# A change to a kernel

A Trainium2 kernel in Tile. Each change is traced through the code before it is run; then its result is given, and at the end why.

## The inputs

From the reference program:

~~~python
kernel_name = 'mk_seq_preln_d2_jaxref_r8_b7c2e4'
~~~

The reference program's inputs, by name, type and shape:

~~~text
L0_attn_x: float32 [8, 1024, 128]
L0_attn_Wq: float32 [256, 128]
L0_attn_Wkv_down: float32 [64, 128]
L0_attn_Wk_up: float32 [256, 64]
L0_attn_Wv_up: float32 [256, 64]
L0_attn_Wo: float32 [128, 256]
L0_ffn_gate_w: float32 [14, 128]
L0_ffn_w1: float32 [14, 128, 256]
L0_ffn_b1: float32 [14, 256]
L0_ffn_w2: float32 [14, 256, 128]
L0_ffn_b2: float32 [14, 128]
L1_attn_Wq: float32 [128, 128]
L1_attn_Wk: float32 [128, 128]
L1_attn_Wv: float32 [128, 128]
L1_attn_Wo: float32 [128, 128]
L1_ffn_router_w: float32 [8, 128]
L1_ffn_W1: float32 [8, 128, 512]
L1_ffn_b1: float32 [8, 512]
L1_ffn_W2: float32 [8, 512, 128]
L1_ffn_b2: float32 [8, 128]
~~~

## The kernel

This version passes the check below. Parts that the changes do not touch are left out, as marked.

~~~python
from contextlib import ExitStack
from types import SimpleNamespace
import concourse.bass as bass
import concourse.tile as tile
from concourse import mybir
from concourse._compat import with_exitstack
F32 = mybir.dt.float32
BF16 = mybir.dt.bfloat16
U32 = mybir.dt.uint32
AF = mybir.ActivationFunctionType
ALU = mybir.AluOpType
AX = mybir.AxisListType
PSUM = bass.MemoryType.PSUM
P = 128
NB = 8
T = 1024
D = 128
CPB = T // P
NCHUNK = NB * CPB
# ... lines 20 to 23 left out
E0, F0 = 14, 256
K0 = F0 // P
CAP0 = NB * T
TW0 = 256
TI0 = TW0 // P
NT0 = 2 * NB * T // TW0 + E0 - 1
SOONER = 6
NT0_SOON = (2 * SOONER * T - E0 * (TW0 - 1)) // TW0
NT0_REST = NT0 - NT0_SOON
NT0_MAIN = 72 - NT0_SOON
REG0 = TW0 + CAP0
ROWS0 = E0 * REG0 + TW0
# ... lines 36 to 39 left out
SUB = 64
LOW = 3e38
PAIR = 2
NPAIR = NCHUNK // PAIR
FEPS = 1e-6
E1, F1 = 8, 512
K1 = F1 // P
CAP1 = 1280
STEPS1 = 29
UNIT = 16
BLK = 512
# ... lines 51 to 57 stand in the diff
L_END = L_B2 + D
C_ID, C_CAUS, C_LOW, C_BD, C_HM, C_I14, C_I8, C_SCAN = 0, 128, 264, 392, 536, 540, 554, 562
C_SEL = 192
C_E0 = 626
C_TW = C_E0 + E0
C_J = C_TW + CAP0 // TW0
C_TOK = C_J + NT0
C_END = C_TOK + NCHUNK
@with_exitstack
def tile_two_layers(
    ctx: ExitStack,
# ... lines 69 to 71 left out
):
    nc = tc.nc
    keep = ctx.enter_context(tc.tile_pool(name="keep", bufs=1))
    stat = ctx.enter_context(tc.tile_pool(name="stat", bufs=2))
    xs = []
    for b in range(NB):
        xb = keep.tile([P, CPB, D], F32, name=f"x{b}", tag=f"x{b}")
# ... lines 79 to 83 left out
    ident = cst[:, C_ID:C_ID + P]
# ... lines 85 to 90 left out
    ones = keep.tile([P, P], F32, name="ones")
# ... lines 92 to 95 left out
    def keep_busy(bank, n):
        for _ in range(n):
            nc.tensor.matmul(
                bank.rearrange("p (a b) -> p a b", a=2), lhsT=ones_b[:, :P],
                rhs=ones_b.unsqueeze(1).to_broadcast([P, 2, 2 * P]), start=True, stop=True,
            )
    last_dve = []
    class Recorded:
        def __getattr__(self, name):
            def issue(*args, **kw):
                ins = getattr(nc.vector, name)(*args, **kw)
# ... lines 107 to 109 left out
    vec = Recorded()
# ... lines 111 to 113 left out
    def filled(tab, name, rest, ne, grid=None):
        per = CAP0 // TW0
        if grid is None:
            grid = tab.tile([P, ne, per], F32, name=f"grid{name}", bufs=1)
        nc.vector.tensor_tensor(
            grid, rest.unsqueeze(2).to_broadcast([P, ne, per]),
            cst[:, C_TW:C_TW + per].unsqueeze(1).to_broadcast([P, ne, per]), ALU.is_gt,
        )
        tiles = tab.tile([P, ne], F32, name=f"tiles{name}")
        nc.vector.tensor_reduce(tiles, grid, AX.X, ALU.add)
        upto = tab.tile([P, ne], F32, name=f"upto{name}")
        nc.vector.tensor_tensor_scan(upto, ones[:, :ne], tiles, 0.0, ALU.mult, ALU.add)
        return tiles, upto
    def leads(tab, name, base, ne):
        lead = tab.tile([P, ne + 1], F32, name=f"lead{name}")
        nc.vector.memset(lead[:, ne:], float(ne * REG0))
        nc.vector.tensor_tensor(lead[:, :ne], base, cst[:, C_E0:C_E0 + ne], ALU.add)
        hop = tab.tile([P, ne], F32, name=f"hop{name}")
        nc.vector.tensor_tensor(hop, lead[:, 1:], lead[:, :ne], ALU.subtract)
        return lead, hop
    def of_tiles(tab, name, lead, hop, upto, ne):
        j = cst[:, C_TOK:C_TOK + 1]
        past, hops = (tab.tile([P, ne], F32, name=f"{name}{which}") for which in ("past", "hops"))
        nc.vector.tensor_scalar(past, upto, j, None, ALU.is_le)
        nc.vector.tensor_tensor(hops, past, hop, ALU.mult)
        both = tab.tile([P, 2], F32, name=f"both{name}")
        nc.vector.tensor_reduce(both[:, 0:1], hops, AX.X, ALU.add)
        nc.vector.scalar_tensor_tensor(both[:, 0:1], j, float(TW0), both[:, 0:1], ALU.mult, ALU.add)
        nc.vector.tensor_scalar(both[:, 0:1], both[:, 0:1], lead[:, 0:1], float(ne * REG0), ALU.add, ALU.min)
        nc.vector.tensor_reduce(both[:, 1:2], past, AX.X, ALU.add)
        nc.vector.tensor_scalar(both[:, 1:2], both[:, 1:2], float(ne - 1), None, ALU.min)
        return both
    def numbered(tab, name, both, ps, nt):
        for i in range(2):
            nc.tensor.transpose(ps[:, i, :], both[:, i:i + 1], ident)
        def copies():
            numbers = [tab.tile([1, nt], mybir.dt.int32, name=f"{name}_j{i}") for i in range(2)]
            for i in range(2):
# ... lines 152 to 170 stand in the diff
            if j not in held:
                n = min(6, nt - j)
                _, values = nc.values_load_multi_w_load_instructions(
                    table[0:1, j:j + n], engines=[engine], min_val=0, max_val=top,
                    skip_runtime_bounds_check_because="the table is clamped where it is made",
                )
                held.update(zip(range(j, j + n), values))
            return held.pop(j)
        return value
    def behind(ins, name, kind=mybir.DependencyClass.NoSync):
        tc.add_manual_dep(
            ins, name, mybir.DependencyInfo(kind, mybir.DependencyReason.DATA), reason="the order of issue"
        )
    layer0 = ctx.enter_context(ExitStack())
    routes = layer0.enter_context(tc.tile_pool(name="routes", bufs=1))
    dram = ctx.enter_context(tc.tile_pool(name="dram", bufs=1, space=bass.MemoryType.DRAM))
    rows_in = dram.tile([ROWS0, D], F32, name="rows_in")
    rows_out = dram.tile([NT0 * TW0, D], F32, name="rows_out")
    shares = routes.tile([P, 2, NB, CPB], F32, name="shares")
    counts = routes.tile([P, E0], F32, name="counts")
    nc.gpsimd.memset(counts, 0.0)
# ... lines 192 to 194 left out
    tab0 = layer0w.enter_context(tc.tile_pool(name="b_tab", bufs=1, side="right"))
    chosen = tab0.tile([P, 2, NB, CPB], F32, name="chosen")
    ranks = tab0.tile([P, 2, NB, CPB], F32, name="ranks")
    def tiles0(blob, tables, work, bank, first, last):
        engines = mybir.EngineType.SP, mybir.EngineType.DVE
        tops = E0 * REG0, E0 - 1
        looks = {}
        def look(j, i):
            soon = j < NT0_SOON
# ... lines 204 to 209 left out
        def fetch(j):
            r = look(j, 0)
            t = work.tile([P, TI0, D], F32, name="xr", bufs=6)
            ins = tc.keep_in_program_order(nc.sync.dma_start(
                out=t, in_=rows_in[bass.ds(r, TW0), :].rearrange("(p i) d -> p i d", i=TI0)
            )).ins
            if j < NT0_SOON:
                tc.declare_no_dep(ins, group="late_rows", reason="whole tiles of earlier rows")
                tc.add_to_no_dep_group("fetched", ins)
            return t
        def stage(j):
            e = look(j, 1)
            t = work.tile([P, 1, B_END], F32, name="wt", bufs=4)
            vec.tensor_copy(t, blob[:, bass.ds(e, 1), :])
            return t[:, 0, :]
        def turn(t):
            ps = bank((P, TI0, P), "px")
            for i in range(TI0):
                nc.tensor.transpose(ps[:, i, :], t[:, i, :], ident)
            xt = work.tile([P, TW0], F32, name="xt", bufs=3)
            nc.scalar.copy(xt, ps.rearrange("p i t -> p (i t)"))
            return xt
# ... lines 232 to 256 left out
        made, ahead = [], [fetch(j) for j in range(first, min(first + 4, last))]
        weights = [stage(j) for j in range(first, first + 2)]
        t = ahead.pop(0)
        ready = [(t, turn(t))]
# ... lines 261 to 276 left out
    with ExitStack() as ph:
        wts = ph.enter_context(tc.tile_pool(name="a_w", bufs=1))
        work = ph.enter_context(tc.tile_pool(name="a_work", bufs=2))
        powers = ph.enter_context(ExitStack())
        exps = [
            powers.enter_context(tc.tile_pool(name=f"a_exps{i}", bufs=n, side="right")) for i, n in enumerate((1, 2, 4))
        ]
        exps[0].tile([P, E0 * B_END - 4 * 4 * BLK], F32, name="room")
        stat0 = ph.enter_context(tc.tile_pool(name="a_stat", bufs=2))
        big = layer0w.enter_context(tc.tile_pool(name="a_big", bufs=7, space=PSUM))
# ... lines 287 to 336 left out
        def bank(shape=(P, BLK), name="big"):
            return big.tile(list(shape), F32, name=name, tag="big")
        class Norm:
            def __init__(self, b, c0, n, xn, xt):
                self.b, self.c0, self.n, self.xn, self.xt = b, c0, n, xn, xt
                self.off = stat0.tile([P, n], F32, name=f"off{n}", bufs=3)
                self.st = stat0.tile([P, n, 6], F32, name=f"bnst{n}", bufs=2)
# ... lines 344 to 448 left out
        nums, dens, tops = {}, {}, []
# ... lines 450 to 467 left out
        def settle(n, qb, late=False):
# ... lines 469 to 474 left out
                turned = work.tile([P, BLK // 32, 32], F32, name="dens", bufs=1)
# ... lines 476 to 478 left out
                s = work.tile([P, BLK // 32, 32], F32, name="dens", bufs=1)
# ... lines 480 to 492 left out
        moving = []
# ... lines 494 to 497 left out
            def __init__(self, b, c0, n):
                self.b, self.c0, self.n = b, c0, n
                self.shape = [P, n, E0]
                self.flat = "p c e -> p (c e)"
                self.copy = nc.scalar.copy if n == CPB else vec.tensor_copy
                self.stat = stat0
                self.kept = {} if not c0 else {
                    name: routes.tile([P, CPK, *rest], F32, name=f"{name}_late")
                    for name, rest in (("pr", (E0,)), ("top2", ()))
                }
# ... lines 508 to 526 left out
            def tile(self, name, shape=None, **kw):
                if self.stat is not stat0:
                    return self.stat.tile(shape or self.shape, F32, name=f"{name}_late", bufs=1)
                return stat0.tile([P, CPB, *(shape or self.shape)[2:]], F32, name=name, **kw)[:, :self.n]
# ... lines 531 to 563 left out
                rest = self.tile("rest", bufs=1)
# ... lines 565 to 582 left out
            def softmax(self):
                self.p1, self.p2 = (self.tile(name, [P, self.n]) for name in ("p1", "p2"))
                vec.tensor_reduce(self.p1, self.ex, AX.X, ALU.add)
                vec.reciprocal(self.p1, self.p1)
                vec.tensor_tensor(self.p2, self.e2, self.p1, ALU.mult)
# ... lines 588 to 596 left out
                self.both = stat0.tile([P, E0, CPB + 1], F32, name="both", bufs=1)
# ... lines 598 to 602 left out
                ahead = stat0.tile([P, E0, CPB + 1], F32, name="ahead", bufs=1)
# ... lines 604 to 637 left out
                to = self.tile("to", [P, n])
# ... lines 639 to 642 left out
                def move(j, spaced):
                    ins = nc.gpsimd.indirect_dma_start(
                        out=rows_in, out_offset=bass.IndirectOffsetOnAxis(ap=at[:, j:j + 1], axis=0),
                        in_=xn[:, c0 + j, :], in_offset=None,
                    )
                    tc.declare_no_dep(ins.ins, group="rows_in", reason="rows are distinct")
                    tc.add_to_no_dep_group("rows_in", ins.ins)
                    if b >= SOONER:
                        tc.declare_no_dep(ins.ins, group="fetched", reason="whole tiles of earlier rows")
                        tc.add_to_no_dep_group("late_rows", ins.ins)
                    tc.keep_in_program_order(ins)
                    if spaced:
                        behind(ins.ins, last_dve[0], mybir.DependencyClass.Sync)
                    last_move[:] = [ins.ins.name]
# ... lines 657 to 712 left out
        def at(h, f, *args):
            todo[h].append(lambda: f(*args))
# ... lines 715 to 759 left out
        def complete(b, h0):
            f, norm = Finish(b, 0, CPB), []
            last = b == NB - 2
# ... lines 763 to 773 left out
            if last:
                steps = (
# ... lines 776 to 793 left out
        def last_half():
            h0, f, norm = 64 * (NB - 1) + 1, Finish(NB - 1, 0, CPK), []
            product(h0 + 46, f.project, 0)
            at(h0 + 47, lambda: norm.append(f.norm()))
            for i in range(2):
                at(h0 + 47, lambda i=i: norm[0].stats(2 * i))
            at(h0 + 47, lambda: norm[0].power()())
            at(h0 + 48, lambda: norm[0].offset())
            for i in range(2):
                at(h0 + 48 + i, lambda i=i: norm[0].scaled(2 * i))
            product(h0 + 50, lambda: norm[0].turned(0))
            product(h0 + 51, f.logits)
            product(h0 + 58, f.rank)
            for h, step in zip((52, 53, 53, 54, 55, 55, 56, 59, 60, 60), (
                f.first, f.exponentials, f.second, f.third, f.fourth, f.exponential2, f.count, f.places, f.softmax,
                f.weights,
            )):
                at(h0 + h, step)
        soon = SimpleNamespace()
        def soon_total():
            ps = bank((P, E0), "tot")
            nc.tensor.matmul(ps, lhsT=ones, rhs=counts, start=True, stop=True)
            def less():
# ... lines 817 to 835 stand in the diff
                soon.numbers = copies()
            return copy
        for f in range(NB):
            frame(f)
# ... lines 840 to 848 stand in the diff
            def both():
                invert()
                at(h + wait, divide())
            at(h + 1, both)
        def summed(h, n, qb, e):
            add_up(n, qb, e, True, True)
            settle_soon(h, n, qb, 5 if h + LEAD + 5 < STEPS else 2)
        SPLIT = 5
        weighing, follow, tie = None, [], []
        h = 0
        for n, qb in blocks:
            for kc in range(CPB):
                for hp in range(2):
                    quiet = h + LEAD >= STEPS
                    if hp == 0:
                        e = exps[1 if h // 2 % 6 > 3 else 2].tile([P, 4, BLK], F32, name="e")
                    ahead = apart.pop(h)
                    if hp == 0 and not quiet:
                        if spreading and h % HALVES == 2 * SPLIT:
                            ahead.append(split)
                        for piece in ahead:
# ... lines 870 to 912 left out
                    if kc % 2 == 1 and hp == 1 and not quiet:
                        if kc == 1:
                            total = exps[0].tile([P, 4, BLK], F32, name="total", bufs=2)
                        for i in range(4):
                            ins = pinned(
# ... lines 918 to 926 left out
                    if hp == 1:
                        weighing = (n, qb, kc, e)
                        if kc % 2 == 0:
                            first = e
# ... lines 931 to 941 left out
        blob = layer0w.enter_context(
            tc.tile_pool(name="blob", bufs=1, side="right", reuse_waits="tile")
# ... lines 944 to 947 left out
        tile_work = tiling.enter_context(
            tc.tile_pool(name="b_work", bufs=2, side="right", reuse_waits="tile")
        )
        by_hand = {mybir.EngineType.PE, mybir.EngineType.DVE, mybir.EngineType.Activation}
        hand.enter_context(tc.manual_schedule(engines=by_hand))
        tables0 = SimpleNamespace(soon=soon.numbers)
        run = tiles0(blob, tables0, tile_work, bank, 0, NT0_SOON + NT0_MAIN)
# ... lines 955 to 970 left out
        def logits():
            f.logits()()
# ... lines 973 to 986 left out
            rest, tables0.base = (tile_work.tile([P, E0], F32, name=f"{name}_rest") for name in ("rest", "base"))
            nc.vector.scalar_tensor_tensor(rest, soon.taken, float(-TW0), ps, ALU.mult, ALU.add)
            _, tables0.upto = filled(tile_work, "_rest", rest, E0)
            nc.vector.scalar_tensor_tensor(tables0.base, tables0.upto, float(-TW0), ps, ALU.mult, ALU.add)
        def rest_leads():
            tables0.lead, tables0.hop = leads(tile_work, "_rest", tables0.base, E0)
        def rest_of_tiles():
            tables0.both = of_tiles(tile_work, "_rest", tables0.lead, tables0.hop, tables0.upto, E0)
# ... lines 995 to 998 left out
        def places():
# ... lines 1000 to 1006 left out
            for b in range(0, NB, 2):
                for k in range(2):
# ... lines 1009 to 1022 left out
                    to, lm, bk = mine
# ... lines 1024 to 1033 left out
        for piece in (
            invert, divided, projected, measured, scaled, lambda: norm.turned(0), logits, chosen_once, chosen_twice, counted, ranked, f.places, rest_total,
            rest_leads, rest_of_tiles, rest_numbered, rest_copied,
        ):
# ... lines 1038 to 1044 left out
    wts1 = ctx.enter_context(tc.tile_pool(name="c_w", bufs=1))
# ... lines 1046 to 1055 left out
    counts1 = keep.tile([P, E1], F32, name="counts1")
    rows1 = dram.tile([ROWS1, RW1], F32, name="rows1")
# ... lines 1058 to 1081 left out
    def warm():
        row = wts1.tile([P, D], F32, name="unread")
# ... lines 1084 to 1091 left out
    for i, _ in enumerate(run):
# ... lines 1093 to 1097 left out
        next(placing, None)
    assert next(placing, None) is None
    hand.close()
    tiling.close()
    crowd0 = nc.values_load(
        over0, min_val=0, max_val=NT0, skip_runtime_bounds_check_because="it is made of counts",
    )
    with tc.If(crowd0 > 0):
        with ExitStack() as ph:
            crowd_work = ph.enter_context(tc.tile_pool(name="f_work", bufs=2, reuse_waits="tile"))
            with tc.manual_schedule(engines=by_hand):
                for _ in tiles0(blob, tables0, crowd_work, bank, NT0_SOON + NT0_MAIN, NT0):
                    pass
    layer0w.close()
    pv = keep.tile([P, E1, NCHUNK], F32, name="pv")
# ... lines 1113 to 1118 stand in the diff
        stat1 = ph.enter_context(tc.tile_pool(name="c_stat", bufs=2))
        pk = ph.enter_context(tc.tile_pool(name="c_pk", bufs=1, space=PSUM))
        pm = ph.enter_context(tc.tile_pool(name="c_pm", bufs=3, space=PSUM))
        ph.enter_context(tc.manual_schedule(
            engines={mybir.EngineType.PE, mybir.EngineType.DVE, mybir.EngineType.Activation}
        ))
        PPB = CPB // PAIR
        TP = PAIR * P
        gots, accs, norms, xns, xTs, qks, qms, kks, ams = ({} for _ in range(9))
        states, oTs, os_, atts, rows, xT2s = ({} for _ in range(6))
        def at_pair(p):
            b, i = divmod(p, PPB)
            return b, slice(PAIR * i, PAIR * i + PAIR)
        def tokens_of(p):
            b, cs = at_pair(p)
            return rows[b][:, cs, D:2 * D]
        def stats(p):
# ... lines 1136 to 1144 left out
            ins = tc.keep_in_program_order(nc.gpsimd.tensor_tensor(rs, ve, mhalf[:, :PAIR], ALU.pow)).ins
# ... lines 1146 to 1168 left out
        def gather(p, i):
# ... lines 1170 to 1172 left out
            for k in range(2):
                ins = tc.keep_in_program_order(nc.gpsimd.indirect_dma_start(
                    out=gots[p][:, i, k, :], out_offset=None, in_=rows_out,
                    in_offset=bass.IndirectOffsetOnAxis(
# ... lines 1177 to 1180 left out
        def weigh1(p):
            b, cs = at_pair(p)
            if p % PPB == 0:
                rows[b] = work.tile([P, CPB, RW1], F32, name="row", bufs=5)
# ... lines 1185 to 1335 left out
        def project_out(p):
            attT = atts.pop(p)
            py = pm.tile([P, PAIR, D], F32, name="py", tag="pm")
# ... lines 1339 to 1354 left out
        moving = []
        class Route:
            def __init__(self, b, c0, n):
                self.b, self.c0, self.n = b, c0, n
                self.shape = [P, n, E1]
            def tile(self, name, shape=None):
                return stat1.tile([P, CPB, *(shape or self.shape)[2:]], F32, name=name, bufs=1)[:, :self.n]
            def logits(self):
                lg = pm.tile(self.shape, F32, name="lg", tag="pm")
                for j in range(self.n):
                    c = self.c0 + j
                    nc.tensor.matmul(
                        lg[:, j, :], lhsT=xT2s[self.b][:, c * P:(c + 1) * P], rhs=router_sb, start=True, stop=True
                    )
                mx = self.tile("mx1", [P, self.n])
                nc.vector.tensor_reduce(mx, lg, AX.X, ALU.max)
                self.pr = self.tile("pr1")
                nc.vector.tensor_tensor(
                    self.pr, lg, mx.unsqueeze(2).to_broadcast(self.shape), ALU.subtract
                )
            def exponentials(self):
                self.ex = self.tile("ex1")
                nc.scalar.activation(self.ex, self.pr, AF.Exp)
            def softmax(self):
                self.top = self.tile("top", [P, self.n])
                nc.vector.tensor_reduce(self.top, self.ex, AX.X, ALU.add)
                nc.vector.reciprocal(self.top, self.top)
# ... lines 1382 to 1389 left out
                self.oh = self.tile("oh")
# ... lines 1391 to 1393 left out
            def count(self):
                n = self.n
                mine, ahead = (stat1.tile([P, E1, CPB + 1], F32, name=name, bufs=1) for name in ("mine", "ahead1"))
                if n < CPB:
                    nc.vector.memset(mine, 0.0)
                nc.vector.tensor_copy(mine[:, :, 0], counts1)
                nc.vector.tensor_copy(mine[:, :, 1:n + 1].rearrange("p e c -> p c e"), self.oh)
                flat = "p e c -> p (e c)"
                nc.vector.tensor_tensor_scan(
                    ahead.rearrange(flat), restart1.rearrange(flat), mine.rearrange(flat), 0.0, ALU.mult, ALU.add
                )
                nc.vector.tensor_copy(counts1, ahead[:, :, CPB])
                self.mine, self.ahead = mine[:, :, 1:n + 1], ahead[:, :, :n]
            def rank(self):
                ps = pm.tile([P, E1, self.n], F32, name="rk", tag="pm")
                flat = "p e c -> p (e c)"
                nc.tensor.matmul(ps.rearrange(flat), lhsT=below, rhs=self.mine, start=True, stop=False)
                nc.tensor.matmul(ps.rearrange(flat), lhsT=ones, rhs=self.ahead, start=False, stop=True)
                self.pick = self.tile("cand1")
                nc.vector.tensor_tensor(self.pick, ps.rearrange("p e c -> p c e"), self.oh, ALU.mult)
            def places(self):
                b, c0, n = self.b, self.c0, self.n
                to = self.tile("to1", [P, n])
                nc.vector.tensor_reduce(to, self.pick, AX.X, ALU.add)
# ... lines 1418 to 1424 stand in the diff
                    pv[:, :, c0:c0 + self.n].rearrange("p e c -> p c e"), self.oh,
# ... lines 1426 to 1438 stand in the diff
            )
            behind(ins, last.name)
            since.append(ins.name)
        def gather_to(n):
            for h in range(gathered[0], min(n, PAIR * NPAIR)):
                gather(*divmod(h, PAIR))
            gathered[0] = max(n, gathered[0])
        def stage(p, f, *args):
            if 0 <= p < NPAIR:
                f(p, *args)
        def scatter(n):
            for _ in range(n):
                if moving:
                    moving.pop(0)()
# ... lines 1453 to 1457 left out
        slots = {}
        def planned(t, r, plan):
            pieces = (
                r.logits, r.choose, r.exponentials, r.count, r.softmax, r.rank, r.places, r.keep_top,
            )
            for f, (n, slot) in zip(pieces, plan):
                slots.setdefault((t + n, slot), []).append(f)
        late_half.stat = stat1
        slots[5, 2] = [late_half.exponentials, late_half.exponential2]
        slots[6, 1] = [late_half.softmax]
        slots[7, 1] = [late_half.weights]
        for b in range(NB - 2):
            planned(PPB * b + PPB + 2, Route(b, 0, CPB), (
                (0, 2), (1, 0), (1, 0), (2, 0), (2, 0), (3, 0), (3, 1), (3, 1),
            ))
# ... lines 1473 to 1478 stand in the diff
        gather_to(4)
        combined(0)
        gather_to(6)
        offset(0)
        front_norm(0)
        front_transposed(0)
        combined(1)
        gather_to(8)
        front_project(0)
        combined(2)
        gather_to(9)
        offset(1)
        front_norm(1)
        front_transposed(1)
        offset(2)
        store_nil(E1)
        for t in range(NPAIR):
            stage(t + 3, weigh1)
            stage(t, keys_values)
# ... lines 1498 to 1503 stand in the diff
            pieces(t, -1)
            gather_to(12 + 2 * t if t > 2 else (10, 13, 16)[t])
            scattered = 1 if 12 + 2 * t < PAIR * NPAIR else 2
            scatter(scattered)
            stage(t + 2, front_transposed)
            stage(t - 2, att_transposed)
            stage(t + 3, combine, 1)
            stage(t, advance, 0, 0)
            stage(t + 3, stats)
            gather_to(13 + 2 * t if t > 2 else (11, 14, 17)[t])
            scatter(scattered)
# ... lines 1515 to 1524 stand in the diff
            stage(t, advance, 1, 0)
            if t == NPAIR - 1:
# ... lines 1527 to 1532 stand in the diff
            elif t < E1 // 2 + E1:
                e = t - E1 // 2
                nc.scalar.dma_start(out=blob_1[:, e, :], in_=blob1[:, e, :])
# ... lines 1536 to 1680 stand in the diff
            ))
@with_exitstack
def dropped(ph, tc, nc, v):
    res = ph.enter_context(tc.tile_pool(name="e_res", bufs=1))
    work = ph.enter_context(tc.tile_pool(name="e_work", bufs=2))
    psum = ph.enter_context(tc.tile_pool(name="e_ps", bufs=2, space=PSUM))
    ones, pv = v.ones, v.pv
    full = [P, E1, NCHUNK]
    thr = res.tile([P, E1], F32, name="thr")
    nc.vector.memset(thr, 0.0)
    cmp = res.tile(full, F32, name="cmp")
    def wide(t):
        return t.unsqueeze(2).to_broadcast(full)
    def count(t):
        n = work.tile([P, E1], F32, name="n")
        nc.vector.tensor_reduce(n, t, AX.X, ALU.add)
        ps = psum.tile([P, E1], F32, name="pc", tag="pc")
        nc.tensor.matmul(ps, lhsT=ones, rhs=n, start=True, stop=True)
# ... lines 1699 to 1707 left out
    above = res.tile(full, F32, name="above")
# ... lines 1709 to 1711 left out
    at = res.tile(full, F32, name="at")
    nc.vector.tensor_tensor(at, pv, wide(thr), ALU.is_equal)
    flat = "p e c -> p (e c)"
    before = psum.tile(full, F32, name="pc", tag="pc")
    nc.tensor.matmul(before.rearrange(flat), lhsT=v.below, rhs=at.rearrange(flat), start=True, stop=True)
# ... lines 1717 to 1732 left out
    to = res.tile([P, NCHUNK], F32, name="to_d")
    nc.vector.scalar_tensor_tensor(to, kept, float(NB * T), v.tok, ALU.mult, ALU.add)
    rows = res.tile([P, NCHUNK], U32, name="rows_d")
    nc.vector.tensor_copy(rows, to)
    w = v.blob_1[:, 0, :]
    for blk in range(NBLK):
        row = work.tile([P, CPK, RW1], F32, name="row")
        for i in range(CPK):
            c = blk * CPK + i
            nc.gpsimd.indirect_dma_start(
                out=row[:, i, :], out_offset=None, in_=v.rows1,
                in_offset=bass.IndirectOffsetOnAxis(ap=v.where1[:, c:c + 1], axis=0),
# ... lines 1745 to 1748 left out
        xt = work.tile([P, BLK], F32, name="xt")
# ... lines 1750 to 1752 left out
            ps = psum.tile([P, BLK], F32, name="ph")
            nc.tensor.matmul(ps, lhsT=w[:, L_W1 + k * P:L_W1 + (k + 1) * P], rhs=xt, start=True, stop=True)
            nc.scalar.activation(g[:, k, :], ps, AF.Relu, bias=w[:, L_B1 + k:L_B1 + k + 1])
        py = psum.tile([P, CPK, D], F32, name="py")
# ... lines 1757 to 1779 left out
    lo, hi, group = (i.ravel() for i in np.indices((2, 2, 4)))
# ... lines 1781 to 1793 left out
def kernel(**inputs):
# ... lines 1795 to 1840 left out
    for name, v in given.items():
        v = np.ascontiguousarray(v)
        arrays[f"in_{name}"] = v
        args.append(nc.dram_tensor(f"in_{name}", v.shape, mybir.dt.from_np(v.dtype), kind="ExternalInput").ap())
    args.append(nc.dram_tensor("out_x", (NB, T, D), F32, kind="ExternalOutput").ap())
# ... lines 1846 to 1849 left out
~~~

## The check

Each version is built for the chip and then run in the instruction-level simulator with its race detector on. The run must end, and the outputs must be finite and agree with the reference within bounds. A version can fail by a data race, a semaphore race, a deadlock, NaN or inf, wrong values, a read of memory that it has not written, or a refusal by the build. The simulator fills memory that was never written with NaN and refuses most reads of bytes that still belong to an earlier tile. Tile gives a tile its slot at its first write; tiles of one tag take their slots in the order in which the code first writes them, while other ready work may be reordered; a deadlock over slots is found when the kernel is built.

## Change 1, to the kernel above

~~~diff
--- before.py
+++ after.py
@@ -51,7 +51,10 @@
 CPK = BLK // P
 NBLK = NB * T // BLK
 NT1 = NB * T // TW0 + E1 - 1
-NT1_MAIN = 36
+SOONER1 = 5
+NT1_SOON = (SOONER1 * T - E1 * (TW0 - 1)) // TW0
+NT1_REST = NT1 - NT1_SOON
+NT1_MAIN = 36 - NT1_SOON
 ROWS1 = E1 * REG0 + TW0
 RW1 = 2 * D + 1
 L_W1, L_W2, L_B1, L_B2 = 0, F1, F1 + K1 * D, F1 + K1 * D + K1
@@ -152,19 +155,33 @@
                 nc.vector.tensor_copy(numbers[i], ps[:, i, :nt])
             return numbers
         return copies
-    def expert_tables(tab, psum, ptag, counts, ne, nt, unread, fill):
-        tot = psum.tile([P, ne], F32, name="tot", tag=ptag)
-        nc.tensor.matmul(tot, lhsT=ones, rhs=counts, start=True, stop=True)
-        keep_busy(unread, 14)
-        tiles, upto = filled(tab, "1", tot, ne)
-        base = tab.tile([P, ne], F32, name="base")
-        nc.vector.scalar_tensor_tensor(base, upto, float(-TW0), tot, ALU.mult, ALU.add)
-        lead, hop = leads(tab, "1", base, ne)
-        both = of_tiles(tab, "1", lead, hop, upto, ne)
-        copies = numbered(tab, "1", both, psum.tile([1, 2, P], F32, name="both_t", tag=ptag), nt)
-        keep_busy(unread, fill)
-        row_j, exp_j = copies()
-        return SimpleNamespace(exp_j=exp_j, row_j=row_j, tot=tot, upto=upto)
+    def first_tiles(tab, soon, nt, ne, grid):
+        soon.tiles, soon.upto = filled(tab, "0", soon.rest, ne, grid)
+        yield
+        before, soon.base, soon.taken = (tab.tile([P, ne], F32, name=f"{name}0") for name in ("before", "base", "taken"))
+        vec.tensor_tensor(before, soon.upto, soon.tiles, ALU.subtract)
+        vec.tensor_scalar(soon.base, before, float(-TW0), None, ALU.mult)
+        soon.lead, soon.hop = leads(tab, "0", soon.base, ne)
+        vec.tensor_scalar(soon.taken, soon.upto, float(nt), None, ALU.min)
+        vec.tensor_scalar(before, before, float(nt), None, ALU.min)
+        vec.tensor_tensor(soon.taken, soon.taken, before, ALU.subtract)
+        yield
+        soon.both = of_tiles(tab, "0", soon.lead, soon.hop, soon.upto, ne)
+        yield
+    class Shelf:
+        def __init__(self, board=None):
+            self.board, self.at = board, 0
+        def tile(self, shape, dtype, name=None, **kw):
+            n = 1
+            for size in shape[1:]:
+                n *= size
+            part = self.board[:shape[0], self.at:self.at + n]
+            self.at += n
+            if dtype != F32:
+                part = part.bitcast(dtype)
+            if len(shape) == 3:
+                part = part.rearrange("p (a b) -> p a b", a=shape[1])
+            return part
     def looked_up(table, nt, engine, top):
         held = {}
         def value(j):
@@ -817,19 +834,12 @@
                 soon.rest = tab0.tile([P, E0], F32, name="rest0")
                 vec.tensor_scalar(soon.rest, ps, float(1 - TW0), None, ALU.add)
             return less
-        def soon_filled():
-            grid = work.tile([P, E0, CAP0 // TW0], F32, name="dens", bufs=1)
-            soon.tiles, soon.upto = filled(tab0, "0", soon.rest, E0, grid)
-        def soon_leads():
-            before, soon.base, soon.taken = (tab0.tile([P, E0], F32, name=f"{name}0") for name in ("before", "base", "taken"))
-            vec.tensor_tensor(before, soon.upto, soon.tiles, ALU.subtract)
-            vec.tensor_scalar(soon.base, before, float(-TW0), None, ALU.mult)
-            soon.lead, soon.hop = leads(tab0, "0", soon.base, E0)
-            vec.tensor_scalar(soon.taken, soon.upto, float(NT0_SOON), None, ALU.min)
-            vec.tensor_scalar(before, before, float(NT0_SOON), None, ALU.min)
-            vec.tensor_tensor(soon.taken, soon.taken, before, ALU.subtract)
-        def soon_of_tiles():
-            soon.both = of_tiles(tab0, "0", soon.lead, soon.hop, soon.upto, E0)
+        steps = []
+        def soon_step():
+            if not steps:
+                grid = work.tile([P, E0, CAP0 // TW0], F32, name="dens", bufs=1)
+                steps.append(first_tiles(tab0, soon, NT0_SOON, E0, grid))
+            next(steps[0])
         def soon_numbered():
             copies = numbered(tab0, "soon", soon.both, bank((1, 2, P), "both_t"), NT0_SOON)
             def copy():
@@ -840,9 +850,8 @@
         last_half()
         h0 = 64 * (NB - 1)
         product(h0 + 25, soon_total)
-        at(h0 + 47, soon_filled)
-        at(h0 + 49, soon_leads)
-        at(h0 + 51, soon_of_tiles)
+        for i in range(3):
+            at(h0 + 47 + 2 * i, soon_step)
         product(h0 + 53, soon_numbered)
         def settle_soon(h, n, qb, wait):
             invert, divide = settle(n, qb, h + LEAD >= STEPS)
@@ -1113,6 +1122,71 @@
     late = ctx.enter_context(tc.tile_pool(name="late", bufs=1))
     blob_1 = late.tile([P, E1, L_END], F32, name="blob_1")
     where1 = late.tile([P, NCHUNK], U32, name="where1")
+    out_rows = out.rearrange("b t d -> (b t) d")
+    tables1 = SimpleNamespace()
+    class Tiles1:
+        def __init__(self, numbers, last, held, bank, copy, soon=False):
+            self.held, self.bank, self.copy, self.soon = held, bank, copy, soon
+            self.row_of = looked_up(numbers[0], last, mybir.EngineType.SP, E1 * REG0)
+            self.expert_of = looked_up(numbers[1], last, mybir.EngineType.DVE, E1 - 1)
+        def fetch(self, j):
+            r = self.row_of(j)
+            t = self.held("xr", [P, TI0, RW1], F32, j)
+            ins = nc.sync.dma_start(
+                out=t.rearrange("p i d -> p (i d)"),
+                in_=rows1[bass.ds(r, TW0), :].rearrange("(p i) d -> p (i d)", i=TI0),
+            )
+            if self.soon:
+                tc.keep_in_program_order(ins)
+                tc.declare_no_dep(ins.ins, group="late_rows1", reason="whole tiles of earlier rows")
+                tc.add_to_no_dep_group("fetched1", ins.ins)
+            return t
+        def stage(self, j):
+            e = self.expert_of(j)
+            t = self.held("wt", [P, 1, L_END], F32, j)
+            nc.vector.tensor_copy(t, blob_1[:, bass.ds(e, 1), :])
+            return t[:, 0, :]
+        def turn(self, j, t):
+            ps = self.bank("px", [P, TI0, P])
+            for i in range(TI0):
+                nc.tensor.transpose(ps[:, i, :], t[:, i, :D], ident)
+            xt = self.held("xt", [P, TW0], F32, j)
+            self.copy(xt, ps.rearrange("p i t -> p (i t)"))
+            return xt
+        def hidden(self, j, w, xt):
+            g = self.held("g", [P, K1, TW0], F32, j)
+            for k in range(K1):
+                ps = self.bank("ph", [P, TW0])
+                nc.tensor.matmul(
+                    ps, lhsT=w[:, L_W1 + k * P:L_W1 + (k + 1) * P], rhs=xt, start=True, stop=True
+                )
+                nc.scalar.activation(g[:, k, :], ps, AF.Relu, bias=w[:, L_B1 + k:L_B1 + k + 1])
+            return g
+        def output(self, j, t, w, g):
+            ps = self.bank("py", [P, TI0, D])
+            for i in range(TI0):
+                for k in range(K1):
+                    nc.tensor.matmul(
+                        ps[:, i, :], lhsT=g[:, k, i * P:(i + 1) * P],
+                        rhs=w[:, L_W2 + k * D:L_W2 + (k + 1) * D], start=k == 0, stop=k == K1 - 1,
+                    )
+            at = self.held("to", [P, TI0], U32, j)
+            nc.vector.tensor_copy(at, t[:, :, 2 * D])
+            y = self.held("y", [P, TI0, D], F32, j)
+            nc.vector.tensor_tensor(
+                y, ps, w[:, L_B2:L_B2 + D].unsqueeze(1).to_broadcast([P, TI0, D]), ALU.add
+            )
+            nc.vector.tensor_tensor(y, y, t[:, :, D:2 * D], ALU.add)
+            group = "soon_out" if self.soon else "rest_out"
+            for i in range(TI0):
+                ins = nc.gpsimd.indirect_dma_start(
+                    out=out_rows, out_offset=bass.IndirectOffsetOnAxis(ap=at[:, i:i + 1], axis=0),
+                    in_=y[:, i, :], in_offset=None, bounds_check=NB * T - 1, oob_is_err=False,
+                )
+                if self.soon:
+                    tc.keep_in_program_order(ins)
+                tc.declare_no_dep(ins.ins, group=group, reason="rows are distinct")
+                tc.add_to_no_dep_group(group, ins.ins)
     with ExitStack() as ph:
         work = ph.enter_context(tc.tile_pool(name="c_work", bufs=2))
         pa = ph.enter_context(tc.tile_pool(name="c_pa", bufs=4, space=PSUM))
@@ -1418,7 +1492,10 @@
                 nc.vector.scalar_tensor_tensor(to, self.which, float(UNIT * REG0), to, ALU.mult, ALU.add)
                 cs = slice(b * CPB + c0, b * CPB + c0 + n)
                 nc.vector.tensor_scalar(where1[:, cs], to, float(TW0), None, ALU.add)
-                moving.extend(lambda c=c: move(rows[b], where1[:, b * CPB:(b + 1) * CPB], c) for c in range(c0, c0 + n))
+                moving.extend(
+                    lambda c=c: move(rows[b], where1[:, b * CPB:(b + 1) * CPB], c, b >= SOONER1)
+                    for c in range(c0, c0 + n)
+                )
             def keep_top(self):
                 c0 = self.b * CPB + self.c0
                 nc.vector.tensor_tensor(
@@ -1426,13 +1503,16 @@
                     self.top.unsqueeze(2).to_broadcast(self.shape), ALU.mult,
                 )
         moves = set()
-        def move(row, at, c):
+        def move(row, at, c, late):
             ins = nc.gpsimd.indirect_dma_start(
                 out=rows1, out_offset=bass.IndirectOffsetOnAxis(ap=at[:, c:c + 1], axis=0),
                 in_=row[:, c, :], in_offset=None,
             ).ins
             tc.declare_no_dep(ins, group="rows1", reason="rows are distinct")
             tc.add_to_no_dep_group("rows1", ins)
+            if late:
+                tc.declare_no_dep(ins, group="fetched1", reason="whole tiles of earlier rows")
+                tc.add_to_no_dep_group("late_rows1", ins)
             moves.add(ins.name)
             last = next(
                 i for i in reversed(nc.cur_bb.bb.instructions) if i.engine == ins.engine and i.name not in moves
@@ -1473,6 +1553,86 @@
         planned(NPAIR - 2, Route(NB - 2, 0, CPB), (
             (0, 2), (0, 2), (0, 2), (1, -1), (1, -1), (1, 0), (1, 1), (1, 2),
         ))
+        shelf = Shelf()
+        soon1 = SimpleNamespace()
+        def soon_total1():
+            shelf.board = keep.tile([P, CPB * D], F32, name="shelf", tag="x0")
+            ps = pm.tile([P, E1], F32, name="tot", tag="pm")
+            nc.tensor.matmul(ps, lhsT=ones, rhs=counts1, start=True, stop=True)
+            soon1.rest = shelf.tile([P, E1], F32)
+            nc.vector.tensor_scalar(soon1.rest, ps, float(1 - TW0), None, ALU.add)
+            soon1.steps = first_tiles(shelf, soon1, NT1_SOON, E1, None)
+        def soon_step1():
+            next(soon1.steps)
+        def soon_numbered1():
+            ps = pm.tile([1, 2, P], F32, name="both_t", tag="pm")
+            soon1.numbers = numbered(shelf, "soon", soon1.both, ps, NT1_SOON)()
+        slots[PPB * SOONER1 + 5, 2] = [soon_total1]
+        for i, piece in enumerate((soon_step1, soon_step1, soon_step1, soon_numbered1)):
+            slots.setdefault((PPB * SOONER1 + 6 + i // 2, 1 + i % 2), []).append(piece)
+        def soon_tiles1():
+            boxes = []
+            def held(name, shape, dtype, j):
+                if name == "xr":
+                    return keep.tile(shape, dtype, name=f"xr{j % 3}", tag=f"x{3 + j % 3}")
+                if name == "g":
+                    return keep.tile(shape, dtype, name=f"g{j % 2}", tag=f"x{1 + j % 2}")
+                if not boxes:
+                    for _ in range(2):
+                        box = Shelf(work.tile([P, CPB * RW1], F32, name="row", bufs=5))
+                        boxes.append({
+                            "wt": box.tile([P, 1, L_END], F32), "xt": box.tile([P, TW0], F32),
+                            "y": box.tile([P, TI0, D], F32), "to": box.tile([P, TI0], U32),
+                        })
+                return boxes[j % 2][name]
+            def bank(name, shape):
+                if name == "ph":
+                    return pa.tile(shape, F32, name="a")
+                return pm.tile(shape, F32, name=name, tag="pm")
+            run = Tiles1(soon1.numbers, NT1_SOON, held, bank, nc.scalar.copy, soon=True)
+            n = NT1_SOON
+            ts = [run.fetch(j) for j in range(3)]
+            yield
+            ws = [run.stage(j) for j in range(2)]
+            xts = [run.turn(j, ts[j]) for j in range(2)]
+            gs = []
+            yield
+            for j in range(n + 1):
+                if j < n:
+                    gs.append(run.hidden(j, ws[j], xts[j]))
+                yield
+                if not j:
+                    continue
+                run.output(j - 1, ts[j - 1], ws[j - 1], gs[j - 1])
+                if j + 2 < n:
+                    ts.append(run.fetch(j + 2))
+                if j + 1 < n:
+                    ws.append(run.stage(j + 1))
+                    xts.append(run.turn(j + 1, ts[j + 1]))
+                yield
+        soon_run1 = soon_tiles1()
+        def fill(t, n=1):
+            for _ in range(n):
+                if t >= NPAIR - 2:
+                    next(soon_run1, None)
+        def rest_total1():
+            ps = pm.tile([P, E1], F32, name="tot", tag="pm")
+            nc.tensor.matmul(ps, lhsT=ones, rhs=counts1, start=True, stop=True)
+            rest, tables1.base = (shelf.tile([P, E1], F32) for _ in range(2))
+            nc.vector.scalar_tensor_tensor(rest, soon1.taken, float(-TW0), ps, ALU.mult, ALU.add)
+            most, more = (shelf.tile([1, 1], F32) for _ in range(2))
+            nc.vector.tensor_reduce(most, ps[0:1, 1:], AX.X, ALU.max)
+            _, tables1.upto = filled(shelf, "_rest", rest, E1)
+            nc.vector.scalar_tensor_tensor(tables1.base, tables1.upto, float(-TW0), ps, ALU.mult, ALU.add)
+            tables1.over = shelf.tile([1, 1], mybir.dt.int32)
+            nc.vector.tensor_scalar(more, tables1.upto[0:1, E1 - 1:], float(-NT1_MAIN), 0.0, ALU.add, ALU.max)
+            nc.vector.scalar_tensor_tensor(tables1.over, most, float(-CAP1), more, ALU.add, ALU.max)
+        def rest_of_tiles1():
+            lead, hop = leads(shelf, "_rest", tables1.base, E1)
+            tables1.both = of_tiles(shelf, "_rest", lead, hop, tables1.upto, E1)
+        def rest_numbered1():
+            ps = pm.tile([1, 2, P], F32, name="both_t", tag="pm")
+            tables1.copies = numbered(shelf, "rest", tables1.both, ps, NT1_REST)
         def pieces(t, slot):
             for f in slots.pop((t, slot), ()):
                 f()
@@ -1498,6 +1658,7 @@
             stage(t + 2, front_norm)
             stage(t + 3, combine, 0)
             stage(t, scores1)
+            fill(t)
             stage(t - 1, advance, 1, 1)
             stage(t - 1, within)
             stage(t - 3, offset)
@@ -1515,10 +1676,12 @@
             stage(t - 3, back_norm)
             pieces(t, 0)
             stage(t + 1, front_project)
+            fill(t)
             stage(t, advance, 0, 1)
             pieces(t, 1)
             stage(t - 1, turned)
             stage(t - 1, divide)
+            fill(t)
             stage(t + 3, offset)
             stage(t - 3, back_transposed)
             stage(t - 2, project_out)
@@ -1527,6 +1690,9 @@
                 scatter(5)
             stage(t - 2, stats)
             pieces(t, 2)
+            fill(t)
+            if t == NPAIR - 3:
+                next(soon_run1)
             if t < E1 // 2:
                 for e in range(2 * t, 2 * t + 2):
                     store_nil(e)
@@ -1536,145 +1702,101 @@
         assert not slots
         p = NPAIR - 1
         within(p)
+        fill(p)
         att_transposed(p - 1)
         offset(p - 2)
         back_norm(p - 2)
         scatter(3)
         turned(p)
         divide(p)
+        fill(p)
         project_out(p - 1)
         back_transposed(p - 2)
         stats(p - 1)
+        fill(p)
         att_transposed(p)
+        fill(p)
         project_out(p)
         stats(p)
         offset(p - 1)
         back_norm(p - 1)
+        fill(p)
         first, second = (Route(NB - 1, c0, CPB // 2) for c0 in (0, CPB // 2))
         first.logits()
-        unread = pa.tile([P, BLK], F32, name="a")
-        keep_busy(unread, 5)
         first.choose()
         first.exponentials()
         offset(p)
         back_norm(p)
+        fill(p)
         back_transposed(p - 1)
         first.count()
         back_transposed(p)
+        fill(p)
         first.rank()
         first.places()
         scatter(4)
-        second.logits()
-        keep_busy(unread, 11)
         first.softmax()
         first.keep_top()
+        second.logits()
+        fill(p)
         second.choose()
         second.exponentials()
         second.count()
+        fill(p)
         second.rank()
+        rest_total1()
+        fill(p)
         second.places()
         scatter(4)
+        rest_of_tiles1()
+        fill(p, 2)
+        rest_numbered1()
+        fill(p)
+        tables1.rest = tables1.copies()
         second.softmax()
+        second.keep_top()
         assert not moving
-        second.keep_top()
-    out_rows = out.rearrange("b t d -> (b t) d")
+        for _ in soon_run1:
+            pass
     with ExitStack() as ph:
-        tab = ph.enter_context(tc.tile_pool(name="d_tab", bufs=1, reuse_waits="tile"))
-        over = tab.tile([1, 1], mybir.dt.int32, name="over")
-        tables = SimpleNamespace()
-        def tiles1(main, first, last):
+        def rest_tiles1(main, first, last):
             work = main.enter_context(tc.tile_pool(name="d_work", bufs=2, reuse_waits="tile"))
             px = main.enter_context(tc.tile_pool(name="d_px", bufs=2, space=PSUM, reuse_waits="tile"))
             ph_ps = main.enter_context(tc.tile_pool(name="d_ph", bufs=4, space=PSUM, reuse_waits="tile"))
             py_ps = main.enter_context(tc.tile_pool(name="d_py", bufs=2, space=PSUM, reuse_waits="tile"))
-            if first == 0:
-                with tc.manual_schedule(engines={mybir.EngineType.PE, mybir.EngineType.DVE}):
-                    unread = ph_ps.tile([P, BLK], F32, name="unread", tag="ph")
-                    tables.__dict__.update(expert_tables(tab, px, "px", counts1, E1, NT1, unread, 42).__dict__)
-                    most = tab.tile([1, 1], F32, name="most")
-                    nc.vector.tensor_reduce(most, tables.tot[0:1, 1:], AX.X, ALU.max)
-                    more = tab.tile([1, 1], F32, name="more")
-                    nc.vector.tensor_scalar(more, tables.upto[0:1, E1 - 1:], float(-NT1_MAIN), 0.0, ALU.add, ALU.max)
-                    nc.vector.scalar_tensor_tensor(over, most, float(-CAP1), more, ALU.add, ALU.max)
-            row_of1 = looked_up(tables.row_j, NT1, mybir.EngineType.SP, E1 * REG0)
-            expert_of1 = looked_up(tables.exp_j, NT1, mybir.EngineType.DVE, E1 - 1)
-            def fetch1(j):
-                r = row_of1(j)
-                t = work.tile([P, TI0, RW1], F32, name="xr", bufs=6)
-                nc.sync.dma_start(
-                    out=t.rearrange("p i d -> p (i d)"),
-                    in_=rows1[bass.ds(r, TW0), :].rearrange("(p i) d -> p (i d)", i=TI0),
-                )
-                return t
-            def stage1(j):
-                e = expert_of1(j)
-                t = work.tile([P, 1, L_END], F32, name="wt", bufs=3)
-                nc.vector.tensor_copy(t, blob_1[:, bass.ds(e, 1), :])
-                return t[:, 0, :]
-            def turn1(t):
-                ps = px.tile([P, TI0, P], F32, name="px")
-                for i in range(TI0):
-                    nc.tensor.transpose(ps[:, i, :], t[:, i, :D], ident)
-                xt = work.tile([P, TW0], F32, name="xt", bufs=3)
-                nc.vector.tensor_copy(xt, ps.rearrange("p i t -> p (i t)"))
-                return xt
-            def hidden1(w, xt):
-                g = work.tile([P, K1, TW0], F32, name="g", bufs=3)
-                for k in range(K1):
-                    ps = ph_ps.tile([P, TW0], F32, name="ph")
-                    nc.tensor.matmul(
-                        ps, lhsT=w[:, L_W1 + k * P:L_W1 + (k + 1) * P], rhs=xt, start=True, stop=True
-                    )
-                    nc.scalar.activation(g[:, k, :], ps, AF.Relu, bias=w[:, L_B1 + k:L_B1 + k + 1])
-                return g
-            def output1(t, w, g):
-                ps = py_ps.tile([P, TI0, D], F32, name="py")
-                for i in range(TI0):
-                    for k in range(K1):
-                        nc.tensor.matmul(
-                            ps[:, i, :], lhsT=g[:, k, i * P:(i + 1) * P],
-                            rhs=w[:, L_W2 + k * D:L_W2 + (k + 1) * D], start=k == 0, stop=k == K1 - 1,
-                        )
-                at = work.tile([P, TI0], U32, name="to", bufs=4)
-                nc.vector.tensor_copy(at, t[:, :, 2 * D])
-                y = work.tile([P, TI0, D], F32, name="y", bufs=4)
-                nc.vector.tensor_tensor(
-                    y, ps, w[:, L_B2:L_B2 + D].unsqueeze(1).to_broadcast([P, TI0, D]), ALU.add
-                )
-                nc.vector.tensor_tensor(y, y, t[:, :, D:2 * D], ALU.add)
-                for i in range(TI0):
-                    ins = nc.gpsimd.indirect_dma_start(
-                        out=out_rows, out_offset=bass.IndirectOffsetOnAxis(ap=at[:, i:i + 1], axis=0),
-                        in_=y[:, i, :], in_offset=None, bounds_check=NB * T - 1, oob_is_err=False,
-                    )
-                    tc.declare_no_dep(ins.ins, group="out", reason="rows are distinct")
-                    tc.add_to_no_dep_group("out", ins.ins)
+            psum = {"px": px, "ph": ph_ps, "py": py_ps}
+            bufs = {"xr": 6, "wt": 3, "xt": 3, "g": 3, "y": 4, "to": 4}
+            def held(name, shape, dtype, j):
+                return work.tile(shape, dtype, name=name, bufs=bufs[name])
+            def bank(name, shape):
+                return psum[name].tile(shape, F32, name=name)
             with tc.manual_schedule(
                 engines={mybir.EngineType.PE, mybir.EngineType.DVE, mybir.EngineType.SP}
             ):
-                made, ahead = [], [fetch1(j) for j in range(first, min(first + 4, last))]
+                run = Tiles1(tables1.rest, last, held, bank, nc.vector.tensor_copy)
+                made, ahead = [], [run.fetch(j) for j in range(first, min(first + 4, last))]
                 t = ahead.pop(0)
-                ready = [(t, stage1(first), turn1(t))]
+                ready = [(t, run.stage(first), run.turn(first, t))]
                 for j in range(first, last):
                     if j + 4 < last:
-                        ahead.append(fetch1(j + 4))
+                        ahead.append(run.fetch(j + 4))
                     if ahead:
                         t = ahead.pop(0)
-                        ready.append((t, stage1(j + 1), turn1(t)))
+                        ready.append((t, run.stage(j + 1), run.turn(j + 1, t)))
                     t, w, xt = ready.pop(0)
-                    made.append((t, w, hidden1(w, xt)))
+                    made.append((j, t, w, run.hidden(j, w, xt)))
                     if len(made) > 1:
-                        output1(*made.pop(0))
-                output1(*made.pop(0))
+                        run.output(*made.pop(0))
+                run.output(*made.pop(0))
         with ExitStack() as main:
-            tiles1(main, 0, NT1_MAIN)
+            rest_tiles1(main, 0, NT1_MAIN)
         crowd = nc.values_load(
-            over, min_val=0, max_val=NB * T,
+            tables1.over, min_val=0, max_val=NB * T,
             skip_runtime_bounds_check_because="it is made of counts",
         )
         with tc.If(crowd > 0):
             with ExitStack() as main:
-                tiles1(main, NT1_MAIN, NT1)
+                rest_tiles1(main, NT1_MAIN, NT1_REST)
             dropped(tc, nc, SimpleNamespace(
                 pv=pv, ones=ones, below=below, scanmask=scanmask, ident=ident, blob_1=blob_1,
                 tok=cst[:, C_TOK:C_TOK + NCHUNK], where1=where1, rows1=rows1, out_rows=out_rows,
~~~

### Trace

1. The diff, hunk by hunk.
 - Constants: SOONER1=5, NT1_SOON, NT1_REST; NT1_MAIN shrinks.
 - `expert_tables` goes; `first_tiles` (generator), `Shelf` (a bump allocator over one tile) arrive.
 - Layer 0: three `soon_*` functions become `soon_step`, same times h0+47, 49, 51.
 - `Tiles1`: the fetch/stage/turn/hidden/output code, with `held` and `bank` supplied from outside.
 - `move` gets `late`, groups "fetched1"/"late_rows1".
 - `shelf` on keep tag x0; `soon_tiles1` on tags x1 to x5, tag "row", PSUM pools pa and pm.
 - `fill` calls in the last two trips and the tail; the tail is reordered; `keep_busy` goes there.
 - `rest_tiles1` replaces `tiles1`; pool d_tab goes.

2. Constants. NT1 = 8192/256+7 = 39. NT1_SOON = (5120-8*255)//256 = 3080//256 = 12. NT1_REST = 27, NT1_MAIN = 24. Whole tiles over eight experts after five frames number at least 3080/256 = 12.03, so 13 or more: all 12 soon tiles are real, whole tiles.

3. Layer 0. `first_tiles` has three yields, and three `next` calls stop at them, so no StopIteration. The grid is still made from `work` tag "dens" at the first step, and the instructions keep their order. `steps` inside `complete` is local there. Nothing differs in the issued code.

4. Is the shelf large enough? Board: CPB*D = 1024 floats. Soon: rest 8, grid 8*32=256, tiles and upto 16, before/base/taken 24, lead 9, hop 8, past/hops 16, both 2, numbers 2*12=24: 363. Rest: 16, most/more 2, filled 272, over 1, lead/hop 17, past/hops/both 18, numbers 2*27=54: 380. The sum 743 fits. Every part is written before it is read: `soon1.rest` by `tensor_scalar`, `taken` in step two, `over` at the end of `rest_total1`. `bitcast` gives the int32 view of 4-byte elements.

5. Does `counts1` hold exactly five frames at `soon_total1`? Its slot is (25,2). Frame 4 is planned at t=22 and counts at (24,0); frame 5 is planned at 26 and counts at (28,0). Five frames exactly. The plain assignment to slots[25,2] overwrites no printed entry: frame 4 uses up to (25,1), frame 5 starts at (26,2). Steps fall at (26,1), (26,2), (27,1), numbers at (27,2), before the first `next(soon_run1)` at the end of t=29.

6. Could a soon fetch run before the rows of frames 0 to 4 are moved? Frame 4 extends `moving` at (25,1), after that trip's scatters. For t>=26, 12+2t is 64 or more, so four moves leave per trip; its eight are issued by t=27. Fetches come from t=29, so the moves precede them and belong only to "rows1", which the fetch does not exclude. Frame 5 extends at (29,1), and its moves carry `late=True`. Late rows lie at ranks at or above the frame-4 counts, while soon tiles cover whole 256-row blocks below; the excluded pairs are disjoint. The rest fetches declare no exclusion and wait for all moves.

7. Arithmetic of the rest. rest = total-256*taken, base = total-256*upto. The last tile of an expert ends at total; the first may reach back over rows already done, by at most 255. Those output rows are written twice with the same values, and "soon_out" and "rest_out" are separate groups, so the second write is ordered behind the first. Tiles past the last are clamped to E1*REG0, and ROWS1 has 256 rows there. `more` compares upto with 24, the new main count.

8. Slots on x tags. xr needs 514 floats, g needs 4*256=1024, both within x's 1024. Frame 5 has pairs 20 to 23, whose stages at t-3 end at t=26, before the writes at t=29. xr(j+2) shares a slot with xr(j-1), and `fetch(j+2)` follows `output(j-1)`. g(j) shares with g(j-2), whose reader `output(j-2)` stands in the preceding trip.

9. Trips of `soon_tiles1`. Start: fetch 0,1,2; stage and turn 0,1. j=0: hidden(0). j=1: hidden(1), output(0), fetch(3), stage(2), turn(2). j=6: hidden(6), output(5), fetch(8), stage(7), turn(7). j=10: output(9), no fetch (12 is not below 12), stage(11), turn(11), with tile 11 fetched at j=9. j=12: output(11) only. Lookups load 0-5 then 6-11. No index runs out.

10. Tag "row", bufs=5. Rows 0 to 7 come first, row 7 at pair 28, t=25. The two boxes are the ninth and tenth, first written at t=30, and need rows 3 and 4, whose moves were issued by t=27. Rows 5, 6, 7 plus two boxes make five. Box: 1156+256+256+2 = 1670 of 2056 floats. Stage j+1 into the same box follows output(j-1); y's outgoing DMA is tracked before rewriting.

11. PSUM deadlock under the manual order? `hidden` takes four "a" tiles in turn, each read by the relu written right after; `turn` and `output` take one pm tile each and consume it at once. `rest_numbered1` holds one pm tile over one `fill`; a segment takes at most py and px, so three of three, then `copies()` frees it. Whether scores or `within` hold all four pa tiles across a `fill` lies in lines left out; the printed lines show no such hold.

12. Pool order. Output scatters are kept in program order; a move goes behind the last non-move Pool instruction, which may now be such a scatter. Each scatter depends only on code written earlier, so no cycle forms.

13. Tail. `second.logits` moves after `first.keep_top`, so the bufs=1 tiles mx1, pr1, ex1, top, oh are rewritten after the first half's readers. `rest_total1` stands after `second.count`, so `counts1` is complete. The eight moves of the last frame are all scattered before `assert not moving`.

14. `rest_tiles1`: main 0..23; crowd 24..26, where the lookup loads min(6, 27-24)=3. Depths equal the former ones. `over` is an int32 view on the living keep tile. blob_1 is loaded from t=4 to 11, well before t=30.

15. Weighing. No fault was found. The riskiest access is the soon fetch of rows1 with its excluded dependencies, closed by `b >= SOONER1` in the move and by frame 4's moves being written by t=27. What remains is PSUM slot pressure in unseen lines. The forecast is a pass.

Verdict before the run: it passes the check (chance of passing: 75 in 100).

### Result

The version passed the check.

## Why change 1 passed

A near version deadlocked:

~~~text
DeadlockException: Deadlock detected!
Tile ex1_22225 (needed by I-22226, InstActivation from kernel.py::1451) is waiting for a slot of tag 'ex1' (without tag= or offset=, a tile's tag is its name) of pool 'c_stat' (bufs=1); all of that tag's slots are held by ex1_22105.
Tile xr1_22280 (needed by I-22281, InstDMACopy from kernel.py::1135) is waiting for a slot of tag 'x4' of pool 'keep' (bufs=1); all of that tag's slots are held by xr1_22033.
Tile oh_22223 (needed by I-22224, InstTensorTensor from kernel.py::1465) is waiting for a slot of tag 'oh' (without tag= or offset=, a tile's tag is its name) of pool 'c_stat' (bufs=1); all of that tag's slots are held by oh_22103.
[cut]
~~~

From that version to this one:

~~~diff
--- before.py
+++ after.py
@@ -170,5 +170,5 @@
         yield
     class Shelf:
-        def __init__(self, board):
+        def __init__(self, board=None):
             self.board, self.at = board, 0
         def tile(self, shape, dtype, name=None, **kw):
@@ -1554,7 +1554,8 @@
             (0, 2), (0, 2), (0, 2), (1, -1), (1, -1), (1, 0), (1, 1), (1, 2),
         ))
-        shelf = Shelf(keep.tile([P, CPB * D], F32, name="shelf", tag="x0"))
+        shelf = Shelf()
         soon1 = SimpleNamespace()
         def soon_total1():
+            shelf.board = keep.tile([P, CPB * D], F32, name="shelf", tag="x0")
             ps = pm.tile([P, E1], F32, name="tot", tag="pm")
             nc.tensor.matmul(ps, lhsT=ones, rhs=counts1, start=True, stop=True)
@@ -1735,4 +1736,6 @@
         first.places()
         scatter(4)
+        first.softmax()
+        first.keep_top()
         second.logits()
         fill(p)
@@ -1751,6 +1754,4 @@
         fill(p)
         tables1.rest = tables1.copies()
-        first.softmax()
-        first.keep_top()
         second.softmax()
         second.keep_top()
~~~

The riskiest spot for slots is the tail, where `first` and `second` are both `Route` objects. `Route.tile` draws from `stat1` with `bufs=1`, and vector, scalar and tensor engines run under `manual_schedule`. The second half can therefore take `ex1` or `oh` only after every reader of the first half's tile, and those readers must not stand, in their own engine's order, behind a waiting write or behind work that depends on it.

`first.softmax()` reads `ex1` and `first.keep_top()` reads `oh`. Here both stand before `second.logits()`, so before `second.choose()` and `second.exponentials()`.

The near version placed the two calls after `tables1.copies()`. Its message shows `oh_22223` waiting for `oh_22103` and `ex1_22225` waiting for `ex1_22105`. The vector engine reached the second half's `oh` write first, and the reader that would free the slot stood later in the same order. The scalar engine's `ex1` write waited likewise. The wait of `xr1_22280` on tag `x4` is likely downstream: that slot's readers stood behind the stalled queues.

The rule is in the message (one slot, held) together with the code's `bufs=1`. In the kernel before the change, the two calls stood after `second.logits()` but before `second.choose()`, which protected it equally.

The trace in hindsight. Step 13 decided it: it lists `ex1` and `oh` among the `bufs=1` tiles "rewritten after the first half's readers", the very order the near version lacked. Step 11 left open whether all four `pa` tiles are held across a `fill`, because those lines are left out; the clean build settles that no slot deadlock arises there. Step 6's excluded dependencies raised no race in the simulator; that settles nothing about the chip (chip: not run). The line that writes `oh` is not printed; that `second.choose()` holds it is likely, from the instruction numbers of `oh_22223` and `ex1_22225`.

To carry over. When steps of two halves sharing `bufs=1` tags are reordered under a manual schedule, check for each tag that every reader of the first half's tile is written before the second half's first write of that tag.
